# A change to a kernel

A Trainium2 kernel in raw Bass. Each change is traced through the code before it is run; then its result is given, and at the end why.

## The kernel

This version passes the check below. Parts that the changes do not touch are left out, as marked.

~~~python
from contextlib import ExitStack
import numpy as np
import concourse.bass as bass
from concourse import mybir
F32 = mybir.dt.float32
U32 = mybir.dt.uint32
ALU = mybir.AluOpType
ACT = mybir.ActivationFunctionType
AX = mybir.AxisListType.X
P = 128
NBATCH, SEQ, HID = 8, 256, 256
TOK = NBATCH * SEQ
TILES = TOK // P
TPB = SEQ // P
# ... lines 15 to 22 left out
NE = 8
# ... lines 24 to 26 left out
NSPARSE = (2 * TOK + NE * (P - 1)) // P
EPS = 1e-5
SA, CA, GA, SB, CB, GB = range(6)
CT_SA, CT_CA = 0, 2
class Sems:
    def __init__(self, nc, ctx):
        self.nc, self.all = nc, []
        ctx.callback(self.free)
# ... lines 35 to 40 left out
class Steps:
    def __init__(self, eng, sem):
        self.eng, self.sem, self.base, self.n = eng, sem, 0, 0
    def start(self, base):
        self.base, self.n = base, 0
    def done(self, ins):
        self.n += 1
# ... lines 48 to 72 stand in the diff
    return dve.tensor_scalar(xn, sb["x"][:, bass.ds(tile, 1), :].rearrange("p o c -> p (o c)"),
                             sb["mv"][:, bass.ds(tile, 1), 0], sb["rstd"][:, bass.ds(tile, 1)], ALU.subtract, ALU.mult)
STEPS = 8
def attention0(nc, io, sb, modd, xs_dram):
    with ExitStack() as ctx:
        s = lambda n, shape: ctx.enter_context(nc.sbuf_tensor(f"l0_{n}", shape, F32))
        sems = Sems(nc, ctx)
# ... lines 80 to 86 left out
        ps = ctx.enter_context(nc.psum_tensor("l0_ps", [P, 8, 512], F32))
        ident = sb["ident"]
        cleared, zero_set = q("cleared"), q("zero_set")
        var_ready, root_done, own_s, zeroed, ga_loaded, xn_ready, unit_ps, unit_sb = (
            q("var_ready"), q("root_done"), q("own"), q("zeroed"), q("ga_loaded"), q("xn_ready"), q("unit_ps"), q("unit_sb"))
# ... lines 92 to 94 left out
        with ExitStack() as pre:
            t = lambda n, shape: pre.enter_context(nc.sbuf_tensor(f"l0_{n}", shape, F32))
            pre_sems = Sems(nc, pre)
            r = lambda n: pre_sems(f"l0_{n}")
            cT, wmod = t("cT", [P, 2, HC, NBATCH]), t("wmod", [P, 2, HC, 6 * HID])
            mod, sign = t("mod", [NBATCH, 2, 6 * HID]), t("sign", [NBATCH, HID])
# ... lines 101 to 107 left out
            block = pre.enter_context(nc.Block())
            @block.sync
            def _(sp):
                sp.dma_start(cT[:], io["cT"]).then_inc(c_loaded, 16)
                for l in range(2):
                    sp.dma_start(wmod[:, l], io["wmod"][:, l]).then_inc(wmod_loaded[l], 16)
                for dst, name in ((wuk, "l0_wuk"), (wuq, "l0_wuq"), (bup, "l0_bup")):
                    sp.dma_start(dst[:], io[name]).then_inc(qk_loaded, 16)
                for dst, name in ((wuv, "l0_wuv"), (woT, "l0_woT")):
                    sp.dma_start(dst[:], io[name]).then_inc(vo_loaded, 16)
                sp.dma_start(sb["ident"][:], io["ident"]).then_inc(rest_loaded, 16)
                sp.dma_start(sb["x"][:], io["x"].rearrange("(t p) c -> p t c", p=P)).then_inc(rest_loaded, 16)
                sp.dma_start(wlat[:], io["l0_wlat"]).then_inc(rest_loaded, 16)
                sp.dma_start(blat[:], io["l0_blat"]).then_inc(rest_loaded, 16)
                sp.dma_start(bo_row[:, 0, :], io["l0_bo"]).then_inc(rest_loaded, 16)
                sp.wait_ge(mod_rows, 1)
                sp.dma_start(modd.rearrange("l b n -> b l n"), mod[:]).then_inc(stored, 16)
                sp.wait_ge(stored, 16)
            @block.scalar
            def _(act):
                act.wait_ge(c_loaded, 16)
                act.activation(cT[:], cT[:], ACT.Silu).then_inc(silu_done, 1)
                act.wait_ge(mod_ps, 2)
                act.activation(mod[:, 1, :].rearrange("p (n c) -> p n c", n=3), ps[0:NBATCH, 3:6, :], ACT.Copy).then_inc(mod_sb, 1)
            @block.tensor
            def _(pe):
# ... lines 134 to 169 left out
            def _(dve):
# ... lines 171 to 173 left out
                dve.tensor_copy(mod[:, 0, :].rearrange("p (n c) -> p n c", n=3), ps[0:NBATCH, 0:3, :]).then_inc(mod_sb, 1)
# ... lines 175 to 196 left out
                dve.tensor_tensor(bo_row[:, 1, :], ps[0:1, 5, 0:HID], bo_row[:, 0, :], ALU.add).then_inc(bias_row, 1)
# ... lines 198 to 212 left out
        prob = s("prob", [P, 2, 4, SEQ])
# ... lines 214 to 218 left out
        S = lambda st: ps[:, 2 * (st % 2):2 * (st % 2) + 2, :]
        C, O, U = ps[:, 6, 0:2 * P], ps[:, 6, 2 * P:2 * P + HID], ps[:, 7, :]
        block = ctx.enter_context(nc.Block())
# ... lines 222 to 229 left out
        def _(sp):
            sp.dma_start(ga[:], modd[0:1, :, GA * HID:(GA + 1) * HID].to_broadcast([P, NBATCH, HID])).then_inc(ga_loaded, 16)
            sp.dma_start(sb["modb"][:], modd[0:1, :, SB * HID:(CB + 1) * HID].to_broadcast([P, NBATCH, 2 * HID])).then_inc(ga_loaded, 16)
            sp.wait_ge(zero_set, 1)
            for l in range(2):
                lists = xs_dram[l].rearrange("(n p r) c -> n p (r c)", p=P, r=4)
                for n in range((NSPARSE + 1) // 4):
                    sp.dma_start(lists[n], zero[:]).then_inc(cleared, 16)
            sp.wait_ge(cleared, 16 * 2 * ((NSPARSE + 1) // 4))
            sp.wait_ge(ga_loaded, 32)
        @block.gpsimd
        def _(pool):
            pool.memset(zero[:], 0.0).then_inc(zero_set, 1)
        @block.tensor
        def _(pe):
# ... lines 245 to 323 left out
        def _(act):
# ... lines 325 to 360 left out
        def _(dve):
# ... lines 362 to 379 left out
            def maxima(n, st):
                dve.wait_ge(scores, n + 1)
                own.done(dve.tensor_reduce(mx[:, st % 2, :], S(st).rearrange("p b (h k) -> p (b h) k", h=2), AX, ALU.max))
                dve.tensor_scalar(mx[:, st % 2, :], mx[:, st % 2, :], -SCALE0, None, ALU.mult).then_inc(max_ready, 1)
# ... lines 384 to 392 left out
            def add_bias(tile):
                dve.wait_ge(out_ps, tile + 1)
                dve.tensor_tensor(y[:], O, bo[:], ALU.add).then_inc(out_read, 1)
            def residual(tile, i):
                x = row(sb["x"], tile)
                dve.wait_ge(out_read, tile + 1)
                own.done(dve.tensor_tensor(y[:], y[:], row(ga, i), ALU.mult))
                own.done(dve.tensor_tensor(x, x, y[:], ALU.add))
                row_stats(dve, sb, tile)
            def batch(i, b, first, last):
                if not first:
                    own.start(before + per_batch * (i - 1))
                for st in range(STEPS):
# ... lines 406 to 415 left out
                    tile = TPB * i + st // 4 - 1
# ... lines 417 to 427 left out
            row_scales(dve, own, sb, var_ready, root_done)
# ... lines 429 to 433 left out
            maxima(1, 1)
            divide(0, 0)
            per_batch = 2 * STEPS + 4
            before = own.n + per_batch - 2
            dve.wait_ge(ga_loaded, 32)
            batches(dve, batch)
# ... lines 440 to 446 stand in the diff
        q = lambda n: sems(f"l1_{n}")
        wlat = s("wlat", [P, HC, P])
        blat = s("blat", [P, 1])
        wqkv = s("wqkv", [P, 384 + 512])
        wkr = s("wkr", [P, HC, P])
        btok = s("btok", [1, 1024])
# ... lines 453 to 455 left out
        rope = s("rope", [P, 2, TPB, DRH])
        ga = s("ga", [P, NBATCH, HID])
# ... lines 458 to 465 left out
        vprod = s("vprod", [P, NH, DH * NH])
        sc = s("sc", [P, 2, NH, NH])
        red = s("red", [P, 3, NH])
        o = s("o", [P, NH * DH])
        oT = s("oT", [P, HC, P])
        y = s("y", [P, HID])
# ... lines 472 to 477 stand in the diff
            q("pool_sprod"), q("dve_sprod"), q("sc_ready"), q("exp_done"), q("p_ready"), q("pool_vprod"), q("o_ready"), q("oT_ps"),
            q("oT_sb"), q("out_ps"), q("out_read"))
        block = ctx.enter_context(nc.Block())
        ident = sb["ident"]
        def tiles(eng, turn):
            for t in (0, 1):
# ... lines 484 to 489 left out
        def score_product(eng, u, a, b):
            n = b - a
            return eng.tensor_tensor(sprod[:, u, a:b, :].rearrange("p i (j d) -> p i j d", j=NH),
                                     qk[:, u, 0, a:b, :].rearrange("p i (o d) -> p i o d", o=1).to_broadcast([P, n, NH, DQK]),
                                     qk[:, u, 1, :, :].rearrange("p (o j) d -> p o j d", o=1).to_broadcast([P, n, NH, DQK]), ALU.mult)
        def value_product(eng, t, u, a, b):
            n = b - a
            return eng.tensor_tensor(vprod[:, a:b, :].rearrange("p i (d j) -> p i d j", d=DH),
                                     sc[:, u, a:b, :].rearrange("p i (o j) -> p i o j", o=1).to_broadcast([P, n, DH, NH]),
# ... lines 499 to 504 stand in the diff
                sp.dma_start(dst[:], io[name]).then_inc(rest_loaded, 16)
            sp.dma_start(ga[:], modd[1:2, :, GA * HID:(GA + 1) * HID].to_broadcast([P, NBATCH, HID])).then_inc(late_loaded, 16)
            sp.dma_start(sb["modb"][:], modd[1:2, :, SB * HID:(CB + 1) * HID].to_broadcast([P, NBATCH, 2 * HID])).then_inc(late_loaded, 16)
        @block.tensor
        def _(pe):
            def front(t, u):
                bank = 2 + 2 * u
                pe.wait_ge(xn_ready, t + 1)
                for c in range(HC):
                    ins = pe.transpose(ps[:, 0, c * P:(c + 1) * P], xn[:, c * P:(c + 1) * P], ident[:])
                ins.then_inc(xT_ps, 1)
                if not isinstance(t, int) or t > 1:
                    pe.wait_ge(tok_sb, t - 1)
                for n in range(2):
                    pe.matmul(ps[:, bank + n, :], ones[:], btok[:, n * 512:(n + 1) * 512], start=True, stop=False)
                pe.wait_ge(hT_sb, t + 1)
                for c in range(HC):
                    ins = pe.matmul(ps[:, 1, 0:P], wlat[:, c, :], hT[:, c, :], start=(c == 0), stop=(c == HC - 1))
                ins.then_inc(lat_ps, 1)
                for c in range(HC):
                    pe.matmul(ps[:, bank, 384:512], hT[:, c, :], wkr[:, c, :], start=False, stop=False)
                pe.wait_ge(lat_sb, t + 1)
                pe.matmul(ps[:, bank, 0:384], cT[:], wqkv[:, 0:384], start=False, stop=True)
                pe.matmul(ps[:, bank + 1, :], cT[:], wqkv[:, 384:896], start=False, stop=True).then_inc(tok_ps, 1)
            def tail(t, first):
                pe.wait_ge(o_ready, t + 1)
                for c in range(HC):
                    ins = pe.transpose(ps[:, 6, c * P:(c + 1) * P], o[:, c * P:(c + 1) * P], ident[:])
# ... lines 533 to 540 left out
            def turn(t, u, i, first, left):
                if left >= 3:
                    front(t + 3, 1 - u)
# ... lines 544 to 546 left out
            for t in range(3):
                front(t, t % 2)
            pe.wait_ge(rest_loaded, 48)
            tiles(pe, turn)
        @block.scalar
        def _(act):
            def front(t, u, b):
                act.activation(xn[:], row(sb["x"], t), ACT.Identity, scale=sb["rstd"][:, bass.ds(t, 1)],
                               bias=sb["shift"][:, bass.ds(t, 1)]).then_inc(xn_ready, 1)
                act.wait_ge(xT_ps, t + 1)
                for c in range(HC):
                    ins = act.activation(hT[:, c, :], ps[:, 0, c * P:(c + 1) * P], ACT.Identity,
                                         scale=sb["modT"][:, 1, CT_CA + c, bass.ds(b, 1)], bias=sb["modT"][:, 1, CT_SA + c, bass.ds(b, 1)])
                ins.then_inc(hT_sb, 1)
                act.wait_ge(lat_ps, t + 1)
                act.activation(cT[:], ps[:, 1, 0:P], ACT.Identity, bias=blat[:]).then_inc(lat_sb, 1)
                act.wait_ge(tok_ps, t + 1)
                if not isinstance(t, int) or t > 1:
                    act.wait_ge(pool_sprod, t - 1)
                    act.wait_ge(dve_sprod, t - 1)
                bank = 2 + 2 * u
                heads = lambda a: a.rearrange("p (h d) -> p h d", h=NH)
                act.activation(qk[:, u, 0, :, 0:DH], heads(ps[:, bank, 0:256]), ACT.Copy)
                act.activation(raw[:, u, :, :].rearrange("p h d -> p (h d)"), ps[:, bank, 256:512], ACT.Copy)
                act.activation(qk[:, u, 1, :, 0:DH], heads(ps[:, bank + 1, 0:256]), ACT.Copy)
                act.activation(v[:, bass.ds(t, 1), :, :].rearrange("p o d j -> p j (o d)"), heads(ps[:, bank + 1, 256:512]),
                               ACT.Copy).then_inc(tok_sb, 1)
            def exp(t, u):
                act.wait_ge(sc_ready, t + 1)
                act.activation(sc[:, u, :, :], sc[:, u, :, :], ACT.Exp, scale=SCALE1).then_inc(exp_done, 1)
            def turn(t, u, i, first, left):
                if left >= 3:
                    front(t + 3, 1 - u, i + (u + 3) // 2)
                if left >= 1:
# ... lines 581 to 591 stand in the diff
        def _(pool):
            def scores(t, u):
                pool.wait_ge(qk_ready, t + 1)
                if not isinstance(t, int) or t > 1:
                    pool.wait_ge(sc_ready, t - 1)
                score_product(pool, u, NH - POOL_S, NH).then_inc(pool_sprod, 1)
            def turn(t, u, i, first, left):
                pool.wait_ge(p_ready, t + 1)
# ... lines 600 to 605 stand in the diff
        @block.vector
        def _(dve):
            own = Steps(dve, own_s)
            def rotate(t, u):
                dve.wait_ge(tok_sb, t + 1)
                r = raw[:, u, :, :]
                table = lambda n, a, b: rope[:, n, u:u + 1, a:b].to_broadcast([P, 2 * NH, b - a])
                hf = DRH // 2
                dve.tensor_tensor(rt[:, 0, :, :], r, table(0, 0, DRH), ALU.mult)
                dve.tensor_tensor(rt[:, 1, :, 0:hf], r[:, :, hf:DRH], table(1, 0, hf), ALU.mult)
                own.done(dve.tensor_tensor(rt[:, 1, :, hf:DRH], r[:, :, 0:hf], table(1, hf, DRH), ALU.mult))
                dve.tensor_tensor(qk[:, u, :, :, DH:DQK].rearrange("p n h d -> p (n h) d"), rt[:, 0, :, :], rt[:, 1, :, :],
                                  ALU.add).then_inc(qk_ready, 1)
                dve.wait_ge(qk_ready, t + 1)
                score_product(dve, u, 0, NH - POOL_S).then_inc(dve_sprod, 1)
            def scores(t, u):
                dve.wait_ge(dve_sprod, t + 1)
                dve.wait_ge(pool_sprod, t + 1)
                own.done(dve.tensor_reduce(sc[:, u, :, :], sprod[:, u, :, :].rearrange("p i (j d) -> p i j d", j=NH), AX, ALU.add))
                own.done(dve.tensor_reduce(red[:, 0, :], sc[:, u, :, :], AX, ALU.max))
                dve.tensor_tensor(sc[:, u, :, :], sc[:, u, :, :], each(0), ALU.subtract).then_inc(sc_ready, 1)
            each = lambda k: red[:, k, :].rearrange("p (i o) -> p i o", o=1).to_broadcast([P, NH, NH])
            def probabilities(t, u):
                dve.wait_ge(exp_done, t + 1)
                own.done(dve.tensor_reduce(red[:, 1, :], sc[:, u, :, :], AX, ALU.add))
                own.done(dve.reciprocal(red[:, 2, :], red[:, 1, :]))
                dve.tensor_tensor(sc[:, u, :, :], sc[:, u, :, :], each(2), ALU.mult).then_inc(p_ready, 1)
            def values(t, u, first):
# ... lines 634 to 638 left out
                dve.tensor_reduce(o[:], vprod[:].rearrange("p i (d j) -> p (i d) j", d=DH), AX, ALU.add).then_inc(o_ready, 1)
            def output(t, b):
                x = row(sb["x"], t)
                dve.wait_ge(out_ps, t + 1)
                dve.tensor_tensor(y[:], ps[:, 7, 0:HID], row(ga, b), ALU.mult).then_inc(out_read, 1)
                dve.wait_ge(out_read, t + 1)
                own.done(dve.tensor_tensor(x, x, y[:], ALU.add))
                row_stats(dve, sb, t)
            def turn(t, u, i, first, left):
                if left > 0:
                    own.start(before if first else before + 7 * t - 1)
                if left >= 2:
                    rotate(t + 2, u)
                if not first:
                    output(t - 1, i - (1 - u))
                if left >= 1:
                    scores(t + 1, 1 - u)
                values(t, u, first)
                if left >= 1:
# ... lines 658 to 664 stand in the diff
            scores(0, 0)
            probabilities(0, 0)
            before = own.n
            dve.wait_ge(late_loaded, 32)
            tiles(dve, turn)
            output(TILES - 1, NBATCH - 1)
class SharedExpert:
    def __init__(self, nc, alloc, sem, w, ident, ps, keep, start, count):
        self.nc, (self.wg, self.wu, self.wd), self.ident, self.ps, self.keep = nc, w, ident, ps, keep
        self.start, self.count = start, count
        self.xT, self.sg, self.gu, self.aT = (
            alloc("xT", [P, 2, HC, P]), alloc("sg", [P, F1]), alloc("gu", [P, 2, F1]), alloc("aT", [P, F1C, P]))
        self.xT_ready, self.g_ps, self.u_ps, self.silu_done, self.a_ready, self.aT_ps, self.aT_sb, self.y_ps, self.y_sb = (
            sem(n) for n in ("xT_ready", "g_ps", "u_ps", "silu", "a_ready", "aT_ps", "aT_sb", "y_ps", "y_sb"))
        self.G, self.U, self.AT, self.Y = (0, 1), (5, 6), 7, 2
    def loop(self, eng, first, both, last):
# ... lines 681 to 683 left out
        with eng.Fori(1, self.count // 2 - 1) as i:
            both(2 * i, 0)
            both(2 * i + 1, 1)
        both(self.count - 2, 0)
        last(self.count - 1)
    def tensor(self, pe):
        half = F1 // 2
        def gate_up(t, u):
            pe.wait_ge(self.xT_ready, t + 1)
            for n in range(2):
                for w, bank, signal in ((self.wg, self.G[n], self.g_ps), (self.wu, self.U[n], self.u_ps)):
# ... lines 695 to 698 left out
        def turn(t, u):
            pe.wait_ge(self.a_ready, 2 * t + 2)
            for k in range(F1C):
                ins = pe.transpose(self.ps[:, self.AT, k * P:(k + 1) * P], self.gu[:, u, k * P:(k + 1) * P], self.ident[:])
# ... lines 703 to 718 left out
    def scalar(self, act):
        half = F1 // 2
        def xt(t, u):
            if not isinstance(t, int) or t > 1:
                act.wait_ge(self.u_ps, 2 * t - 2)
            act.activation(self.xT[:, u, :, :].rearrange("p c q -> p (c q)"), row(self.keep, self.start + t), ACT.Copy).then_inc(self.xT_ready, 1)
        def silu(t):
            for n in range(2):
                act.wait_ge(self.g_ps, 2 * t + n + 1)
                if not isinstance(t, int) or t > 0:
                    act.wait_ge(self.a_ready, 2 * t + n - 1)
                act.activation(self.sg[:, n * half:(n + 1) * half], self.ps[:, self.G[n], 0:half], ACT.Silu).then_inc(self.silu_done, 1)
        def at(t):
            act.wait_ge(self.aT_ps, t + 1)
            act.activation(self.aT[:].rearrange("p k q -> p (k q)"), self.ps[:, self.AT, :], ACT.Copy).then_inc(self.aT_sb, 1)
        def first(t):
            xt(0, 0)
            silu(0)
        def both(t, u):
            xt(t + 1, 1 - u)
            at(t)
            silu(t + 1)
        self.loop(act, first, both, at)
    def mul(self, dve, t, u):
        half = F1 // 2
        for n in range(2):
            dve.wait_ge(self.silu_done, 2 * t + n + 1)
            dve.wait_ge(self.u_ps, 2 * t + n + 1)
            dve.tensor_tensor(self.gu[:, u, n * half:(n + 1) * half], self.sg[:, n * half:(n + 1) * half], self.ps[:, self.U[n], 0:half],
                              ALU.mult).then_inc(self.a_ready, 1)
    def result(self, dve, t):
        dve.wait_ge(self.y_ps, t + 1)
        dve.tensor_copy(row(self.keep, self.start + t), self.ps[:, self.Y, 0:HID]).then_inc(self.y_sb, 1)
    def vector(self, dve):
        def both(t, u):
            self.mul(dve, t + 1, 1 - u)
            self.result(dve, t)
        self.loop(dve, lambda t: self.mul(dve, t, 0), both, lambda t: self.result(dve, t))
EARLY = 8
def mixture(nc, io, sb, modd, l, xs, ys, out):
    F, FC = ((F0, F0C), (F1, F1C))[l]
    ne = NE + l
    nt = NSPARSE
    FP = FC * P
    half = F // 2
    with ExitStack() as ctx:
        s = lambda n, shape, dt=F32: ctx.enter_context(nc.sbuf_tensor(f"m{l}_{n}", shape, dt))
        sems = Sems(nc, ctx)
# ... lines 767 to 774 stand in the diff
        with ExitStack() as rc:
            t_ = lambda n, shape, dt=F32: rc.enter_context(nc.sbuf_tensor(f"r{l}_{n}", shape, dt))
            part_sems = Sems(nc, rc)
            r = lambda n, part_sems=part_sems: part_sems(f"r{l}_{n}")
            h = t_("h", [P, TILES, HID])
            hcur = t_("hcur", [P, TPB, HID])
            xn = t_("xn", [P, TPB, HID])
            wr = t_("wr", [P, HC, NE])
            var_ready, root_done = r("var_ready"), r("root_done")
            hT = t_("hT", [P, 2, HC, P])
            rk = t_("rk", [P, 10, TILES, NE])
            sm = t_("sm", [P, 8, TILES])
            cst = t_("cst", [P, 3 * P + 64 + 16])
            tri, ones_m, rev = cst[:, 0:P], cst[:, P:2 * P], cst[:, 2 * P:2 * P + NE]
            thr, tile_no = cst[:, 2 * P + 16:2 * P + 32], cst[0:1, 2 * P + 32:2 * P + 32 + NSPARSE]
            ex = t_("ex", [P, 4, NE])
            ecmp = t_("ecmp", [P, NE * TILES])
            ejc = t_("ejc", [1, NSPARSE, NE])
            ejs = t_("ejs", [1, nt])
            ps = rc.enter_context(nc.psum_tensor(f"r{l}_ps", [P, 8, 512], F32))
            shared_loaded, xn_ready, scaled, h_kept = r("shared_loaded"), r("xn_ready"), r("scaled"), r("h_kept")
            own_s, loaded, h_ready, hT_ps, hT_sb, logits, masks, ranks, diff, e2, pos_ready, sent = (
                r("own"), r("loaded"), r("h_ready"), r("hT_ps"), r("hT_sb"), r("logits"), r("masks"),
                r("ranks"), r("diff"), r("e2"), r("pos_ready"), r("sent"))
            if l:
                early = SharedExpert(nc, lambda n, shape: t_("s" + n, shape), lambda n: r("s" + n), (wg, wu, wd), sb["ident"], ps, keep, 0, EARLY)
            block = rc.enter_context(nc.Block())
            @block.sync
            def _(sp):
                sp.dma_start(wr[:], io[f"l{l}_wr"]).then_inc(loaded, 16)
                sp.dma_start(cst[:, 0:2 * P + 96], io["cst"]).then_inc(loaded, 16)
                if l:
                    sp.dma_start(wg[:, :, NE, :], io["l1_wg"][:, :, NE, :]).then_inc(shared_loaded, 16)
                    sp.dma_start(wu[:, :, NE, :], io["l1_wu"][:, :, NE, :]).then_inc(shared_loaded, 16)
                    sp.dma_start(wd[:, NE * FC:, :], io["l1_wd"][:, NE * FC:, :]).then_inc(shared_loaded, 16)
                sp.dma_start(wd[:, 0:NE * FC, :], io[f"l{l}_wd"][:, 0:NE * FC, :]).then_inc(w_loaded, 16)
                for c in range(HC):
                    sp.dma_start(wg[:, c, 0:NE, :], io[f"l{l}_wg"][:, c, 0:NE, :]).then_inc(w_loaded, 16)
                    sp.dma_start(wu[:, c, 0:NE, :], io[f"l{l}_wu"][:, c, 0:NE, :]).then_inc(w_loaded, 16)
            @block.scalar
            def _(act):
                row_roots(act, sb, var_ready, root_done)
                act.wait_ge(root_done, 2)
                def rows(tile, t):
                    act.activation(xn[:, t, :], row(sb["x"], tile), ACT.Identity, scale=sb["rstd"][:, bass.ds(tile, 1)],
                                   bias=sb["shift"][:, bass.ds(tile, 1)]).then_inc(xn_ready, 1)
# ... lines 821 to 827 left out
                with act.Fori(0, NBATCH - 1) as i:
                    for t in range(TPB):
                        channels(TPB * i + t, t)
                        act.wait_ge(h_kept, TPB * i + t + 1)
# ... lines 832 to 839 left out
            def _(pe):
# ... lines 841 to 868 left out
            def _(dve):
# ... lines 870 to 872 left out
                with dve.Fori(0, NBATCH) as i:
                    for t in range(TPB):
                        tile = TPB * i + t
                        dve.wait_ge(xn_ready, tile + 1)
                        dve.tensor_tensor(xn[:, t, :], xn[:, t, :], row(sb["modb"], i)[:, HID:2 * HID], ALU.mult).then_inc(scaled, 1)
                        dve.wait_ge(scaled, tile + 1)
                        dve.wait_ge(hT_sb, tile + 1)
                        dve.tensor_tensor(hcur[:, t, :], xn[:, t, :], row(sb["modb"], i)[:, 0:HID], ALU.add).then_inc(h_ready, 1)
# ... lines 881 to 894 left out
                dve.tensor_tensor(v(4), v(2), v(3), ALU.add).then_inc(masks, 1)
# ... lines 896 to 934 left out
            def _(pool):
                with pool.Fori(0, NBATCH) as i:
                    for t in range(TPB):
                        pool.wait_ge(scaled, TPB * i + t + 1)
                        pool.tensor_tensor(row(h, TPB * i + t), xn[:, t, :], row(sb["modb"], i)[:, 0:HID], ALU.add).then_inc(h_kept, 1)
                pool.wait_ge(h_kept, TILES)
                pool.wait_ge(pos_ready, 1)
                for t in range(TILES):
                    for n in range(2):
                        pool.indirect_dma_start(xs[0:NSPARSE * P, :], bass.IndirectOffsetOnAxis(ap=pos[:, n, t:t + 1], axis=0),
                                                h[:, t, :], None, bounds_check=NSPARSE * P - 1).then_inc(sent, 16)
                pool.wait_ge(sent, 16 * 2 * TILES)
        with ExitStack() as ec:
            t_ = lambda n, shape, dt=F32: ec.enter_context(nc.sbuf_tensor(f"e{l}_{n}", shape, dt))
            part_sems = Sems(nc, ec)
            r = lambda n, part_sems=part_sems: part_sems(f"e{l}_{n}")
# ... lines 951 to 960 left out
            block = ec.enter_context(nc.Block())
# ... lines 962 to 964 left out
            def _(sp):
                def load(j, u):
                    src = xs[bass.ds(j * P, P), :]
                    sp.dma_start(xin[:, u, :], src).then_inc(x_loaded[u], 16)
                load(0, 0)
                load(1, 1)
                with sp.Fori(0, (nt - 1) // 2) as i:
                    for u in (0, 1):
                        sp.wait_ge(xT_ps, 2 * i + u + 1)
                        load(2 * i + u + 2, u)
                        sp.wait_ge(y_sb, 2 * i + u + 2)
                        sp.dma_start(ys[bass.ds((2 * i + u) * P, P), :], yo[:, u, :]).then_inc(y_st[u], 16)
                sp.wait_ge(y_sb, nt + 1)
                sp.dma_start(ys[(nt - 1) * P:nt * P, :], yo[:, 0, :]).then_inc(y_st[0], 16)
                sp.wait_ge(y_st[0], 16 * ((nt + 1) // 2))
                sp.wait_ge(y_st[1], 16 * ((nt - 1) // 2))
                sp.wait_ge(x_loaded[1], 16 * ((nt + 1) // 2))
            @block.tensor
            def _(pe):
# ... lines 984 to 1032 left out
            def _(act):
# ... lines 1034 to 1055 left out
            @block.vector
            def _(dve):
# ... lines 1058 to 1062 left out
                def mul(j, u):
                    for n in range(2):
                        dve.wait_ge(silu_done, 2 * j + n + 1)
                        dve.wait_ge(u_ps, 2 * j + n + 1)
                        dve.tensor_tensor(a[:, u, n * half:(n + 1) * half], sg[:, n * half:(n + 1) * half], ps[:, 2 + n, 0:half],
                                          ALU.mult).then_inc(a_ready, 1)
# ... lines 1069 to 1072 left out
                def y(j, u, stores=None):
                    dve.wait_ge(y_ps, j + 1)
                    if stores is not None:
                        dve.wait_ge(y_st[u], stores)
                    dve.tensor_copy(yo[:, u, :], ps[:, 7, 0:HID]).then_inc(y_sb, 1)
                mul(0, 0)
                at(0)
                mul(1, 1)
                y(0, 0)
                at(1)
                mul(2, 0)
                y(1, 1)
                with dve.Fori(1, (nt - 1) // 2) as i:
                    at(2 * i)
                    mul(2 * i + 1, 1)
                    y(2 * i, 0, 16 * i)
                    at(2 * i + 1)
                    mul(2 * i + 2, 0)
# ... lines 1091 to 1168 stand in the diff
            "x": ctx.enter_context(nc.sbuf_tensor("x_tok", [P, TILES, HID], F32)),
            "ident": ctx.enter_context(nc.sbuf_tensor("ident_sb", [P, P], F32)),
            "stats": ctx.enter_context(nc.sbuf_tensor("row_stats", [P, TILES, 6], F32)),
            "mv": ctx.enter_context(nc.sbuf_tensor("row_mv", [P, TILES, 2], F32)),
# ... lines 1173 to 1178 stand in the diff
        }
        modd = nc.dram_tensor("mod_rows", [2, NBATCH, 6 * HID], F32, kind="Internal").ap()
        xs = [nc.dram_tensor(f"xs{l}", [(NSPARSE + 1) * P, HID], F32, kind="Internal").ap() for l in range(2)]
# ... lines 1182 to 1188 stand in the diff
    a = {k: np.asarray(v) for k, v in i.items()}
    o = {}
    o["x"] = a["L0_attn_hidden_states"].reshape(TOK, HID)
    chunks = lambda w: np.ascontiguousarray(w.reshape(-1, P, w.shape[1]).transpose(1, 0, 2))
    o["cT"] = np.ascontiguousarray(np.stack([chunks(a[f"L{l}_c"].T) for l in range(2)], 1))
    o["wmod"] = np.ascontiguousarray(np.stack([chunks(a[f"L{l}_wmod"]) for l in range(2)], 1))
    o["ident"] = np.eye(P, dtype=f)
# ... lines 1196 to 1200 left out
    cst[:, 2 * P + 32:2 * P + 32 + NSPARSE] = np.arange(NSPARSE)
# ... lines 1202 to 1216 left out
    ffn = lambda w: np.ascontiguousarray(w.reshape(w.shape[0], HC, P, -1).transpose(2, 1, 0, 3))
    o["l0_wg"], o["l0_wu"] = (ffn(a[f"L0_ffn_{k}_w"].transpose(0, 2, 1)) for k in ("gate", "up"))
    wd = np.zeros((NE, F0C * P, HID), f)
    wd[:, 0:F0, :] = a["L0_ffn_down_w"].transpose(0, 2, 1)
    o["l0_wd"] = np.ascontiguousarray(wd.reshape(NE * F0C, P, HID).transpose(1, 0, 2))
# ... lines 1222 to 1242 left out
def kernel(**inputs):
# ... lines 1244 to 1247 left out
    io = {k: nc.dram_tensor(f"in_{k}", v.shape, F32, kind="ExternalInput").ap() for k, v in arrays.items()}
# ... lines 1249 to 1252 left out
~~~

## The check

Each version is built for the chip and then run in the instruction-level simulator with its race detector on. The run must end, and the outputs must be finite and agree with the reference within bounds. A version can fail by a data race, a semaphore race, a deadlock, NaN or inf, wrong values, a read of memory that it has not written, or a refusal by the build. The simulator fills memory that was never written with NaN and refuses most reads of bytes that still belong to an earlier tile. The race detector takes semaphore waits and drains, with what follows from them, as order. Queue order serves between TensorE's matmuls and transposes, except in the row-tile case below; on another engine it does not order a compute instruction's write after an earlier compute instruction's read, whatever the distance. It also counts as data races, when nothing orders them, two engines on one PSUM bank and 32-partition quadrant, reads included; two matmuls from different row tiles of one tiling mode into one bank and quadrant; and two Pool instructions in which different Q7 cores both read or both write the same 16 partitions, the cores being counted from each operand's start partition. A wait on an engine's compute instruction covers its earlier compute instructions. Most reads of SBUF or PSUM bytes last written under another tensor's name are refused, padding included.

## Change 1, to the kernel above

~~~diff
--- before.py
+++ after.py
@@ -48,25 +48,25 @@
         ins.then_inc(self.sem, 1)
         self.eng.wait_ge(self.sem, self.base + self.n)
 ROW_STEPS = 6
-def row_scales(dve, own, sb, var_ready, root_done):
-    var, rstd, t = sb["var"][:], sb["rstd"][:], sb["root"][:]
-    for k in range(TILES):
+def row_scales(dve, own, sb, var_ready, root_done, part=slice(0, TILES), before=0):
+    var, rstd, t = sb["var"][:, part], sb["rstd"][:, part], sb["root"][:, part]
+    for k in range(part.start, part.stop):
         ins = dve.bn_aggr(sb["mv"][:, k, :], sb["stats"][:, k, :])
     own.done(ins)
-    dve.tensor_scalar(var, sb["mv"][:, :, 1], EPS, None, ALU.add).then_inc(var_ready, 1)
-    dve.wait_ge(root_done, 1)
+    dve.tensor_scalar(var, sb["mv"][:, part, 1], EPS, None, ALU.add).then_inc(var_ready, 1)
+    dve.wait_ge(root_done, 2 * before + 1)
     own.done(dve.reciprocal(rstd, t))
     own.done(dve.tensor_tensor(t, rstd, rstd, ALU.mult))
     own.done(dve.tensor_tensor(t, t, var, ALU.mult))
     own.done(dve.tensor_scalar(t, t, -0.5, 1.5, ALU.mult, ALU.add))
     own.done(dve.tensor_tensor(rstd, rstd, t, ALU.mult))
-    dve.scalar_tensor_tensor(sb["shift"][:], sb["mv"][:, :, 0], -1.0, rstd, ALU.mult, ALU.mult).then_inc(root_done, 1)
-    dve.wait_ge(root_done, 2)
+    dve.scalar_tensor_tensor(sb["shift"][:, part], sb["mv"][:, part, 0], -1.0, rstd, ALU.mult, ALU.mult).then_inc(root_done, 1)
+    dve.wait_ge(root_done, 2 * before + 2)
 def row_stats(dve, sb, tile):
     return dve.bn_stats(row(sb["stats"], tile), row(sb["x"], tile))
-def row_roots(act, sb, var_ready, root_done):
-    act.wait_ge(var_ready, 1)
-    act.activation(sb["root"][:], sb["var"][:], ACT.Sqrt).then_inc(root_done, 1)
+def row_roots(act, sb, var_ready, root_done, part=slice(0, TILES), before=0):
+    act.wait_ge(var_ready, before + 1)
+    act.activation(sb["root"][:, part], sb["var"][:, part], ACT.Sqrt).then_inc(root_done, 1)
 def row(buf, k):
     return buf[:, bass.ds(k, 1), :].rearrange("p o c -> p (o c)")
 def normalise(dve, sb, tile, xn):
@@ -440,7 +440,36 @@
             context(STEPS * NBATCH - 1, STEPS - 1)
             add_bias(TILES - 1)
             residual(TILES - 1, NBATCH - 1)
-def attention1(nc, io, sb, modd):
+class WayBack:
+    def __init__(self, alloc, sem, sb, l):
+        self.sb, self.l = sb, l
+        self.g = alloc("g", [P, 4, 2, HID])
+        self.gb = alloc("gb", [P, NBATCH, HID])
+        self.acc = alloc("acc", [P, 2, HID])
+        self.got = [sem(f"got{n}") for n in range(4)]
+        self.gb_loaded, self.x_new = sem("gb_loaded"), sem("x_new")
+    def load(self, sp, modd):
+        l = self.l
+        sp.dma_start(self.gb[:], modd[l:l + 1, :, GB * HID:(GB + 1) * HID].to_broadcast([P, NBATCH, HID])).then_inc(self.gb_loaded, 16)
+    def gather(self, pool, ys):
+        for t in range(TILES):
+            if t >= 4:
+                pool.wait_ge(self.x_new, t - 3)
+            for n in range(2):
+                pool.indirect_dma_start(self.g[:, t % 4, n, :], None, ys,
+                                        bass.IndirectOffsetOnAxis(ap=self.sb["pos"][:, n, t:t + 1], axis=0),
+                                        bounds_check=NSPARSE * P - 1).then_inc(self.got[t % 4], 16)
+    def add(self, dve, own, t, shared=None):
+        k, prob, x = t % 4, self.sb["prob"], self.sb["x"][:, t, :]
+        dve.wait_ge(self.got[k], 32 * (t // 4 + 1))
+        acc = self.acc[:, t % 2, :]
+        own.done(dve.tensor_scalar(acc, self.g[:, k, 0, :], prob[:, 0, t:t + 1], None, ALU.mult))
+        own.done(dve.scalar_tensor_tensor(acc, self.g[:, k, 1, :], prob[:, 1, t:t + 1], acc, ALU.mult, ALU.add))
+        if shared is not None:
+            own.done(dve.tensor_tensor(acc, acc, shared, ALU.add))
+        own.done(dve.tensor_tensor(acc, acc, self.gb[:, t // TPB, :], ALU.mult))
+        dve.tensor_tensor(x, x, acc, ALU.add).then_inc(self.x_new, 1)
+def attention1(nc, io, sb, modd, ys):
     with ExitStack() as ctx:
         s = lambda n, shape: ctx.enter_context(nc.sbuf_tensor(f"l1_{n}", shape, F32))
         sems = Sems(nc, ctx)
@@ -472,6 +501,8 @@
         ps = ctx.enter_context(nc.psum_tensor("l1_ps", [P, 8, 512], F32))
         var_ready, root_done, loaded, own_s, onesd = q("var_ready"), q("root_done"), q("loaded"), q("own"), q("ones")
         rest_loaded, late_loaded = q("rest_loaded"), q("late_loaded")
+        back = WayBack(s, q, sb, 0)
+        FIRST, OTHERS = slice(0, 4), slice(4, TILES)
         xn_ready, xT_ps, hT_sb, lat_ps, lat_sb, tok_ps, tok_sb, qk_ready = (
             q("xn_ready"), q("xT_ps"), q("hT_sb"), q("lat_ps"), q("lat_sb"), q("tok_ps"), q("tok_sb"), q("qk_ready"))
         pool_sprod, dve_sprod, sc_ready, exp_done, p_ready, pool_vprod, o_ready, oT_ps, oT_sb, out_ps, out_read = (
@@ -499,6 +530,7 @@
                                      v[:, bass.ds(t, 1), :, :].to_broadcast([P, n, DH, NH]), ALU.mult)
         @block.sync
         def _(sp):
+            back.load(sp, modd)
             for dst, name in ((wlat, "l1_wlat"), (blat, "l1_blat"), (wqkv, "l1_wqkv"), (wkr, "l1_wkr"), (btok, "l1_btok")):
                 sp.dma_start(dst[:], io[name]).then_inc(loaded, 16)
             for dst, name in ((rope, "l1_rope"), (wo, "l1_wo"), (bo, "l1_bo")):
@@ -581,11 +613,13 @@
                     exp(t + 1, 1 - u)
                 act.wait_ge(oT_ps, t + 1)
                 act.activation(oT[:].rearrange("p c q -> p (c q)"), ps[:, 6, 0:HID], ACT.Copy).then_inc(oT_sb, 1)
-            row_roots(act, sb, var_ready, root_done)
+            row_roots(act, sb, var_ready, root_done, FIRST)
             act.wait_ge(root_done, 2)
             act.wait_ge(loaded, 80)
             for t in range(3):
                 front(t, t % 2, t // 2)
+            row_roots(act, sb, var_ready, root_done, OTHERS, 1)
+            act.wait_ge(root_done, 4)
             exp(0, 0)
             tiles(act, turn)
         @block.gpsimd
@@ -600,6 +634,7 @@
                 value_product(pool, t, u, NH - POOL_V, NH).then_inc(pool_vprod, 1)
                 if left >= 2:
                     scores(t + 2, u)
+            back.gather(pool, ys)
             scores(0, 0)
             scores(1, 1)
             tiles(pool, turn)
@@ -658,7 +693,13 @@
                     probabilities(t + 1, 1 - u)
                 assert left < 2 or own.n == 7 - first, own.n
             dve.memset(ones[:], 1.0).then_inc(onesd, 1)
-            row_scales(dve, own, sb, var_ready, root_done)
+            dve.wait_ge(back.gb_loaded, 16)
+            for before, part in enumerate((FIRST, OTHERS)):
+                for t in range(part.start, part.stop):
+                    back.add(dve, own, t)
+                    dve.wait_ge(back.x_new, t + 1)
+                    row_stats(dve, sb, t)
+                row_scales(dve, own, sb, var_ready, root_done, part, before)
             dve.wait_ge(rest_loaded, 48)
             rotate(0, 0)
             rotate(1, 1)
@@ -767,8 +808,7 @@
         q = lambda n: sems(f"m{l}_{n}")
         wg, wu = s("wg", [P, HC, ne, F]), s("wu", [P, HC, ne, F])
         wd = s("wd", [P, ne * FC, HID])
-        pos = s("pos", [P, 2, TILES], U32)
-        prob = s("prob", [P, 2, TILES])
+        pos, prob = sb["pos"], sb["prob"]
         eid = s("eid", [1, nt], U32)
         w_loaded = q("w_loaded")
         keep = s("keep", [P, TILES, HID]) if l else None
@@ -1091,78 +1131,51 @@
                     y(2 * i + 1, 1, 16 * i)
                 at(nt - 1)
                 y(nt - 1, 0, 16 * ((nt - 1) // 2))
+        if l == 0:
+            return
         with ExitStack() as fc:
-            t_ = lambda n, shape, dt=F32: fc.enter_context(nc.sbuf_tensor(f"c{l}_{n}", shape, dt))
+            t_ = lambda n, shape: fc.enter_context(nc.sbuf_tensor(f"c1_{n}", shape, F32))
             part_sems = Sems(nc, fc)
-            r = lambda n, part_sems=part_sems: part_sems(f"c{l}_{n}")
-            g = t_("g", [P, 4, 2, HID])
-            gb = t_("gb", [P, NBATCH, HID])
-            tmp = t_("tmp", [P, 2, HID])
-            got = [r(f"got{n}") for n in range(4)]
-            gb_loaded, x_new, own_s, out_st = r("gb_loaded"), r("x_new"), r("own"), r("out_st")
-            if l:
-                ps = fc.enter_context(nc.psum_tensor("c1_ps", [P, 8, 512], F32))
-                late = SharedExpert(nc, lambda n, shape: t_("s" + n, shape), lambda n: r("s" + n), (wg, wu, wd), sb["ident"], ps, keep,
-                                    EARLY, TILES - EARLY)
+            r = lambda n: part_sems(f"c1_{n}")
+            back = WayBack(t_, r, sb, 1)
+            own_s, out_st = r("own"), r("out_st")
+            ps = fc.enter_context(nc.psum_tensor("c1_ps", [P, 8, 512], F32))
+            late = SharedExpert(nc, lambda n, shape: t_("s" + n, shape), lambda n: r("s" + n), (wg, wu, wd), sb["ident"], ps, keep,
+                                EARLY, TILES - EARLY)
             block = fc.enter_context(nc.Block())
-            if l:
-                @block.tensor
-                def _(pe):
-                    late.tensor(pe)
-                @block.scalar
-                def _(act):
-                    late.scalar(act)
+            @block.tensor
+            def _(pe):
+                late.tensor(pe)
+            @block.scalar
+            def _(act):
+                late.scalar(act)
             @block.sync
             def _(sp):
-                sp.dma_start(gb[:], modd[l:l + 1, :, GB * HID:(GB + 1) * HID].to_broadcast([P, NBATCH, HID])).then_inc(gb_loaded, 16)
-                if l:
-                    for t in range(0, TILES, 2):
-                        sp.wait_ge(x_new, t + 2)
-                        sp.dma_start(out[t * P:(t + 2) * P, :].rearrange("(t p) c -> p t c", p=P), sb["x"][:, t:t + 2, :]).then_inc(out_st, 16)
-                    sp.wait_ge(out_st, 16 * TILES // 2)
+                back.load(sp, modd)
+                for t in range(0, TILES, 2):
+                    sp.wait_ge(back.x_new, t + 2)
+                    sp.dma_start(out[t * P:(t + 2) * P, :].rearrange("(t p) c -> p t c", p=P), sb["x"][:, t:t + 2, :]).then_inc(out_st, 16)
+                sp.wait_ge(out_st, 16 * TILES // 2)
             @block.gpsimd
             def _(pool):
-                for t in range(TILES):
-                    if t >= 4:
-                        pool.wait_ge(x_new, t - 3)
-                    for n in range(2):
-                        pool.indirect_dma_start(g[:, t % 4, n, :], None, ys[0:NSPARSE * P, :],
-                                                bass.IndirectOffsetOnAxis(ap=pos[:, n, t:t + 1], axis=0),
-                                                bounds_check=NSPARSE * P - 1).then_inc(got[t % 4], 16)
+                back.gather(pool, ys)
             @block.vector
             def _(dve):
                 own = Steps(dve, own_s)
-                dve.wait_ge(gb_loaded, 16)
-                def combine(t):
-                    k = t % 4
-                    dve.wait_ge(got[k], 32 * (t // 4 + 1))
-                    acc = tmp[:, t % 2, :]
-                    own.done(dve.tensor_scalar(acc, g[:, k, 0, :], prob[:, 0, t:t + 1], None, ALU.mult))
-                    own.done(dve.scalar_tensor_tensor(acc, g[:, k, 1, :], prob[:, 1, t:t + 1], acc, ALU.mult, ALU.add))
-                    if l:
+                dve.wait_ge(back.gb_loaded, 16)
+                count = TILES - EARLY
+                done = 0
+                for k in range(count + 1):
+                    if k < count:
+                        late.mul(dve, k, k % 2)
+                    if k > 0:
+                        late.result(dve, k - 1)
+                    until = min(2 * k + 1, EARLY + k) if k < count else TILES
+                    for t in range(done, until):
                         if t >= EARLY:
                             dve.wait_ge(late.y_sb, t - EARLY + 1)
-                        own.done(dve.tensor_tensor(acc, acc, keep[:, t, :], ALU.add))
-                    own.done(dve.tensor_tensor(acc, acc, gb[:, t // TPB, :], ALU.mult))
-                    dve.tensor_tensor(sb["x"][:, t, :], sb["x"][:, t, :], acc, ALU.add).then_inc(x_new, 1)
-                    if l == 0:
-                        dve.wait_ge(x_new, t + 1)
-                        row_stats(dve, sb, t)
-                if l == 0:
-                    for t in range(TILES):
-                        combine(t)
-                else:
-                    count = TILES - EARLY
-                    done = 0
-                    for k in range(count + 1):
-                        if k < count:
-                            late.mul(dve, k, k % 2)
-                        if k > 0:
-                            late.result(dve, k - 1)
-                        until = min(2 * k + 1, EARLY + k) if k < count else TILES
-                        for t in range(done, until):
-                            combine(t)
-                        done = until
+                        back.add(dve, own, t, keep[:, t, :])
+                    done = until
 def program(nc, io, out):
     with ExitStack() as ctx:
         sb = {
@@ -1173,6 +1186,8 @@
             "var": ctx.enter_context(nc.sbuf_tensor("row_var", [P, TILES], F32)),
             "root": ctx.enter_context(nc.sbuf_tensor("row_root", [P, TILES], F32)),
             "rstd": ctx.enter_context(nc.sbuf_tensor("row_rstd", [P, TILES], F32)),
+            "pos": ctx.enter_context(nc.sbuf_tensor("list_rows", [P, 2, TILES], U32)),
+            "prob": ctx.enter_context(nc.sbuf_tensor("list_weights", [P, 2, TILES], F32)),
             "shift": ctx.enter_context(nc.sbuf_tensor("row_shift", [P, TILES], F32)),
             "modb": ctx.enter_context(nc.sbuf_tensor("mixture_mod", [P, NBATCH, 2 * HID], F32)),
             "modT": ctx.enter_context(nc.sbuf_tensor("modT", [P, 2, 4, NBATCH], F32)),
@@ -1182,7 +1197,7 @@
         ys = [nc.dram_tensor(f"ys{l}", [NSPARSE * P, HID], F32, kind="Internal").ap() for l in range(2)]
         attention0(nc, io, sb, modd, xs)
         mixture(nc, io, sb, modd, 0, xs[0], ys[0], None)
-        attention1(nc, io, sb, modd)
+        attention1(nc, io, sb, modd, ys[0])
         mixture(nc, io, sb, modd, 1, xs[1], ys[1], out)
 def layout(i):
     f = np.float32
~~~

### Trace

1. Hunks in order.
- `row_scales` / `row_roots` gain `part` and `before`. They touch the `var`, `rstd`, `root`, `mv` and `shift` columns, and the `root_done` and `var_ready` thresholds.
- New class `WayBack`: buffers `g` (8 KiB per partition), `gb` (8 KiB), `acc` (2 KiB); semaphores `got0..3`, `gb_loaded`, `x_new`; methods `load`, `gather`, `add`.
- `attention1` takes `ys`, creates `back`, and sets `FIRST = slice(0, 4)`, `OTHERS = slice(4, 16)`.
- SP: `back.load` comes first.
- ACT: `row_roots(FIRST)`, three `front` calls, then `row_roots(OTHERS, 1)` and `wait_ge(root_done, 4)`.
- Pool: `back.gather` before `scores(0, 0)`.
- DVE: adds, row stats and row scales in two parts before `rotate(0, 0)`.
- `mixture`: `pos`/`prob` come from `sb`; layer 0 returns after the experts; layer 1 uses `back`.
- `program`: two new `sb` tensors; `ys[0]` is passed on.

2. `row_scales` thresholds. With `before=0` they are 1 and 2, as in the old text. With `before=1` they are 3 and 4, and `row_roots` waits `var_ready >= 2`. `root_done` increments go ACT 1, DVE 2, ACT 3, DVE 4. Each increment follows a wait on the one before: ACT's third needs `var_ready` 2, which DVE posts after its own `wait_ge(root_done, 2)`. The semaphore is ordered. Callers without the new arguments keep all 16 columns.

3. Operands of the parts. `sb["mv"][:, part, 1]` is [P, 4] or [P, 12] with a step of two elements, and `sb["var"][:, part]` matches it. All are SBUF fp32 starting at partition 0. FIRST writes columns 0..3 and OTHERS columns 4..15, so ACT's reads of `rstd` and `shift` columns 0..2 do not meet the second part's writes.

4. RAW on `stats`. `row_stats(dve, sb, 3)` is followed by `bn_aggr` for k=0, 1, 2 and then k=3, which reads what that `bn_stats` wrote. No semaphore stands between; three Vector instructions do. The Trainium skill's VectorE page reports that one intervening DVE op removed the stale read it measured, although it does not call the drain a safe fence. For OTHERS the distance is eleven instructions. This stays a possible remark, not a certain fault.

5. `gather` against `add`. For t=0..3 there is no wait: slots 0..3 fill and each `got[k]` reaches 32. For t=4, `wait_ge(x_new, 1)` comes before rewriting slot 0. `add(0)` read slot 0 and posts `x_new` 1 on its last instruction, after `own.done` on both reads. For t=15, the wait is `x_new >= 12`, and slot 3's previous user is t=11, which posts 12. DVE waits `32 * (t // 4 + 1)`: 32 for t=0, 64 for t=4, 128 for t=15. The next gather on a slot starts only after the previous count has been consumed, so two generations never share a count. Both DMAs of one tile must land to reach 32. This part closes.

6. `acc` reuse alternates on `t % 2`. The final `x` add reads `acc`; in attention1 `dve.wait_ge(back.x_new, t + 1)` follows. In the layer 1 tail there is no such wait, but tile t+2 writes the same half only after the `own.done` waits of tile t+1, whose instructions come later on DVE; a wait on an engine's compute instruction covers its earlier compute instructions. Ordered.

7. Writers of the new names. `list_rows` and `list_weights` are written in `mixture`'s routing through `pos` and `prob` and read by the gather and by `add` in a later block. The routing lines are left out, but the alias `pos, prob = sb["pos"], sb["prob"]` keeps one name. `gb` is loaded by `back.load`, and DVE waits `gb_loaded >= 16`. Growth in attention1 is 18 KiB. Its total cannot be formed, as several shapes are left out.

8. ACT and DVE at the start of attention1: does the split of the roots create a cycle? ACT runs:
`row_roots(act, sb, var_ready, root_done, FIRST)`, then `wait_ge(root_done, 2)`, `wait_ge(loaded, 80)`, `front(0, 0, 0)`, `front(1, 1, 0)`, `front(2, 0, 1)`, and only then `row_roots(..., OTHERS, 1)`.
DVE runs adds 0..3, scales FIRST, adds 4..15, scales OTHERS, then `rotate(0, 0)`.

9. First trips. DVE posts `var_ready` 1; ACT posts `root_done` 1; DVE posts 2. ACT enters `front(0)`: the test `t > 1` is false, so it depends only on PE's `xT_ps`, `lat_ps` and `tok_ps`, and it posts `tok_sb` 1. `front(1)` goes the same way and posts `tok_sb` 2. PE's `front(2)` has `pe.wait_ge(tok_sb, 1)`, which is met, so PE supplies `tok_ps` 3. None of this depends on DVE beyond `root_done` 2.

10. Third trip, t=2, a Python int. In ACT's `front`:
`act.wait_ge(tok_ps, t + 1)` needs 3, which is met. Then `if not isinstance(t, int) or t > 1:` is true, so
`act.wait_ge(pool_sprod, t - 1)` and `act.wait_ge(dve_sprod, t - 1)` both need 1. They guard `qk[:, 0]`, which t=2 overwrites.

11. Who posts `dve_sprod` 1? Only `score_product(dve, u, 0, NH - POOL_S).then_inc(dve_sprod, 1)` in `rotate`. The first such call is `rotate(0, 0)`, after the whole `for before, part in enumerate((FIRST, OTHERS))` loop. Who posts `pool_sprod` 1? Pool's `scores(0, 0)`, behind `pool.wait_ge(qk_ready, 1)`, and `qk_ready` is also posted in `rotate(0, 0)`. Both waits therefore need DVE past the loop.

12. Can DVE get past the loop? In its second part, `row_scales` posts `var_ready` 2 and reaches `dve.wait_ge(root_done, 2 * before + 1)`, which is 3. The increments so far are ACT's first and DVE's own, making 2. The third is the Sqrt in `row_roots(..., OTHERS, 1)`, which stands behind `front(2)` in ACT's stream. ACT is held in `front(2)` for `pool_sprod >= 1`, with `dve_sprod >= 1` behind it. ACT waits for DVE, and DVE waits for ACT.

13. Could another increment break it? `root_done` is posted only in `row_roots` and `row_scales`. ACT's queue is strict FIFO, so the later Sqrt cannot pass the wait. The old code took all roots before any `front`, so its DVE went on to `rotate(0, 0)` without needing ACT again. The cycle holds on every schedule.

14. Remaining places. The `for before, ...` loop variable is later overwritten by `before = own.n`, so `turn` sees the count. In layer 1, `keep[:, t, :]` is [P, HID], and for t >= 8 it is guarded by `dve.wait_ge(late.y_sb, t - EARLY + 1)`. Neither matters before the cycle.

15. Weighing. The certain fault is the ACT/DVE cycle in attention1's prologue: ACT in `front(2)` on `dve_sprod`/`pool_sprod`, DVE on `root_done` 3. The short distance between `bn_stats(3)` and `bn_aggr(3)` comes earlier in time but is only a possibility, with three instructions between. The forecast is a run that never ends.

Verdict before the run: it deadlocks (chance of passing: 3 in 100).

### Result

The version failed with a data race.

~~~text
RaceCondition: Single-core race (core 0)
READ(row_stats) without proper synchronization with prior op WRITE(row_stats) which is DVE instruction #1050, but this READ is only synchronized with DVE instructions through #1049.
Prior Instruction I-4515 : DVE BNStats wait:S[l1_x_new]>=4 out=[dt.float32@row_stats_set+18:[[96, 128], [1, 6]]] in=[dt.float32@x_tok_set+768:[[4096, 128], [1, 256]]] 
Current Instruction I-4519 : DVE BNStatsAggregate out=[dt.float32@row_mv_set+6:[[32, 128], [1, 2]]] in=[dt.float32@row_stats_set+18:[[96, 128], [1, 6]]]  update:S[l1_own]++1
~~~

## Trying a fix

Step 4 names the pair: I-4515 is `bn_stats` for t=3 (DVE #1050, after `l1_x_new` 4), I-4519 the k=3 `bn_aggr`, ordered only through #1049. The statistics need `own.done` before aggregation, in both parts. The ACT/DVE cycle of steps 10 to 12 is mended too.

~~~diff
--- before.py
+++ after.py
@@ -617,8 +617,9 @@
             act.wait_ge(root_done, 2)
             act.wait_ge(loaded, 80)
-            for t in range(3):
+            for t in range(2):
                 front(t, t % 2, t // 2)
             row_roots(act, sb, var_ready, root_done, OTHERS, 1)
             act.wait_ge(root_done, 4)
+            front(2, 0, 1)
             exp(0, 0)
             tiles(act, turn)
@@ -699,5 +700,5 @@
                     back.add(dve, own, t)
                     dve.wait_ge(back.x_new, t + 1)
-                    row_stats(dve, sb, t)
+                    own.done(row_stats(dve, sb, t))
                 row_scales(dve, own, sb, var_ready, root_done, part, before)
             dve.wait_ge(rest_loaded, 48)
~~~

Each `bn_stats` is now waited for before `bn_aggr`, also t=15. The 16 extra `own` counts fall before `before = own.n`, so later bases follow. ACT takes the second Sqrt before `front(2)`, so DVE reaches `rotate(0, 0)` and posts `dve_sprod`; fronts 0 and 1 need nothing from it. No space is added. The left-out lines and the later layer 1 code, not yet reached, are the remaining risk. Chance of passing: 87 in 100.

The patched version passed the check.

The pass confirms that the waits order both parts' statistics before aggregation, and that the patched order does not deadlock; the patched version was not run on a chip. It cures the race but adds more order than needed: the last `row_stats` of each part would do, since later `x_new` waits cover the others. The ACT hunk too orders more than the cycle asks: only the part of `front(2, 0, 1)` from its waits on `pool_sprod` and `dve_sprod` had to follow the second Sqrt. No run tested the ACT hunk alone.

## Why change 1 failed

The deciding rule is the check's own: waits and drains, with what follows from them, order compute instructions, and among these queue order serves only between TensorE's matmuls and transposes, except in the row-tile case, so here the instructions in between count for nothing.

A chip's outcome is unclear. The Trainium skill's VectorE page says that the drain does not make a same-engine read-after-write safe, yet one intervening op removed the stale reads it measured.

Before the change the last `row_stats` and `row_scales` stood in different blocks, whose boundary likely protected them.

The trace in hindsight. Step 4 found the exact pair and let it go as "a possible remark, not a certain fault", and step 15 ranked it "only a possibility". A chip measurement cannot weaken a detector whose rules the check prints. Nothing waited on that `row_stats` before the read, so the race was certain, and DVE reaches it before the `root_done` 3 wait of the claimed cycle. The same gap stood for tile 15 before the second `row_scales`.

Steps 8 to 13 hold against the code, but no run showed that deadlock, because the race stopped the run first. The patched version does not have it: `front(2, 0, 1)` follows the second `row_roots` and `act.wait_ge(root_done, 4)`.

To carry over. When a change joins a producing loop and its consumer inside one block, check that a wait or a drain stands between the last trip's final write and the read; the wait may be on the increment of that write or of a later compute instruction of the same engine. Instructions in between are no order for this race detector.
